# A change to a kernel

A Trainium2 kernel in Tile. Each change is traced through the code before it is run; then its result is given, and at the end why.

## The inputs

From the reference program:

~~~python
kernel_name = 'mk_conv_attn_hybrid_d2_conv_nhwc128_90e233'
def setup_inputs(seed: int = 0):
    np.random.seed(seed)
    _w = jnp.asarray
    def _rec_inputs():
        import jax
        import jax.numpy as jnp
        _gk = jax.random.key(seed)
        x = -0.0005207 + 1.001 * jax.random.normal(jax.random.fold_in(_gk, 1), (4, 32, 128, 128), jnp.float32)
        return x
    x = _rec_inputs()
    def _L0_conv_setup():
        import jax, jax.numpy as jnp
        import numpy as np
        R = 2
        key = jax.random.key(seed)
        k1, k2 = jax.random.split(key)
        x = jax.random.normal(k1, (4, 32, 128, 128), dtype=jnp.float32)
        gamma = jax.random.normal(k2, (1,), dtype=jnp.float32)
        return {'x': x, 'gamma': gamma}
    _L0_conv_all = _L0_conv_setup()
    _L0_conv_in = {k: v for k, v in _L0_conv_all.items() if k in ('gamma', )}
    del _L0_conv_all
    def _L1_attn_setup():
        import jax, jax.numpy as jnp
        import numpy as np
        B, N, D = (8, 8192, 128)
        H, KQ = (8, 64)
        key = jax.random.key(seed)
        k1, k2, k3, k4 = jax.random.split(key, 4)
        std = 0.02
        x = jax.random.normal(k1, (B, N, D), dtype=jnp.float32)
        Wk = jax.random.normal(k2, (H, KQ, D), dtype=jnp.float32) * std
        Wq = jax.random.normal(k3, (H, KQ, D), dtype=jnp.float32) * std
        Wv = jax.random.normal(k4, (H, D, D), dtype=jnp.float32) * std
        return {'x': x, 'Wk': Wk, 'Wq': Wq, 'Wv': Wv}
    _L1_attn_all = _L1_attn_setup()
    _L1_attn_in = {k: v for k, v in _L1_attn_all.items() if k in ('Wk', 'Wq', 'Wv', )}
    del _L1_attn_all
    def _L1_ffn_setup():
        import jax, jax.numpy as jnp
        import numpy as np
        B, N, D, C, E, K = (8, 8192, 128, 128, 8, 2)
        key = jax.random.key(seed)
        k0, k1, k2 = jax.random.split(key, 3)
        x = jax.random.normal(k0, (B, N, D), dtype=jnp.float32)
        router_w = jax.random.normal(k1, (D, E), dtype=jnp.float32) * 0.05
        router_b = jnp.zeros((E,), dtype=jnp.float32)
        expert_w = jax.random.normal(k2, (E, D, C), dtype=jnp.float32) * (1.0 / np.sqrt(D))
        expert_b = jnp.zeros((E, C), dtype=jnp.float32)
        return {'x': x, 'router_w': router_w, 'router_b': router_b, 'expert_w': expert_w, 'expert_b': expert_b}
    _L1_ffn_all = _L1_ffn_setup()
    _L1_ffn_in = {k: v for k, v in _L1_ffn_all.items() if k in ('router_w', 'router_b', 'expert_w', 'expert_b', )}
    del _L1_ffn_all
    return {
        "x": x,
        "L0_conv_gamma": _L0_conv_in["gamma"],
        "L1_attn_Wk": _L1_attn_in["Wk"],
        "L1_attn_Wq": _L1_attn_in["Wq"],
        "L1_attn_Wv": _L1_attn_in["Wv"],
        "L1_ffn_router_w": _L1_ffn_in["router_w"],
        "L1_ffn_router_b": _L1_ffn_in["router_b"],
        "L1_ffn_expert_w": _L1_ffn_in["expert_w"],
        "L1_ffn_expert_b": _L1_ffn_in["expert_b"],
    }
~~~

## The kernel

This version passes the check below.

~~~python
from contextlib import ExitStack
from itertools import chain
import concourse.bass as bass
import concourse.tile as tile
from concourse import mybir
from concourse.bass import ts
from concourse.masks import make_identity
from concourse._compat import with_exitstack
F32 = mybir.dt.float32
AF = mybir.ActivationFunctionType
ALU = mybir.AluOpType
AX = mybir.AxisListType
PSUM = bass.MemoryType.PSUM
@with_exitstack
def kernel_body(
    ctx: ExitStack,
    tc: tile.TileContext,
    x: bass.AP,
    gamma: bass.AP,
    wk: bass.AP,
    wq: bass.AP,
    wv: bass.AP,
    router_w: bass.AP,
    router_b: bass.AP,
    expert_w: bass.AP,
    expert_b: bass.AP,
    out: bass.AP,
):
    nc = tc.nc
    P = 128
    B, C, H, W = x.shape
    N = (H // 2) * (W // 2)
    NB = N // P
    CH = 512
    NCH = N // CH
    NJ = CH // P
    HW2 = W // 2
    KT = 32
    S = 32
    NH, KQ, D = wk.shape
    E = router_w.shape[1]
    const = ctx.enter_context(tc.tile_pool(name="const", bufs=1))
    xin = ctx.enter_context(tc.tile_pool(name="xin", bufs=2))
    qpool = ctx.enter_context(tc.tile_pool(name="qpool", bufs=5))
    npool = ctx.enter_context(tc.tile_pool(name="npool", bufs=11))
    big1 = ctx.enter_context(tc.tile_pool(name="big1", bufs=1))
    opool = ctx.enter_context(tc.tile_pool(name="opool", bufs=NCH + 2))
    ppool = ctx.enter_context(tc.tile_pool(name="ppool", bufs=5))
    fpool = ctx.enter_context(tc.tile_pool(name="fpool", bufs=2))
    gpool = ctx.enter_context(tc.tile_pool(name="gpool", bufs=3))
    work = ctx.enter_context(tc.tile_pool(name="work", bufs=2))
    stat = ctx.enter_context(tc.tile_pool(name="stat", bufs=2))
    ps_e = ctx.enter_context(tc.tile_pool(name="ps_e", bufs=2, space=PSUM))
    ps_o = ctx.enter_context(tc.tile_pool(name="ps_o", bufs=1, space=PSUM))
    ps_g = ctx.enter_context(tc.tile_pool(name="ps_g", bufs=1, space=PSUM))
    ps_t = ctx.enter_context(tc.tile_pool(name="ps_t", bufs=2, space=PSUM))
    ps_y = ctx.enter_context(tc.tile_pool(name="ps_y", bufs=2, space=PSUM))
    def psum_t(name):
        return ps_t.tile([P, CH], F32, tag="pt", name=name)
    ident = const.tile([P, P], F32, tag="ident", name="ident")
    make_identity(nc, ident)
    neg_half = const.tile([P, 1], F32, tag="neg_half", name="neg_half")
    nc.gpsimd.memset(neg_half, -0.5)
    ones = const.tile([P, 1], F32, tag="ones", name="ones")
    nc.gpsimd.memset(ones, 1.0)
    rank = const.tile([P, 1, E], F32, tag="rank", name="rank")
    for e in range(E):
        nc.gpsimd.memset(rank[:, :, e : e + 1], float(E - e))
    gam = const.tile([P, 1], F32, tag="gam", name="gam")
    rw_sb = const.tile([P, E], F32, tag="rw", name="rw_sb")
    rb_sb = const.tile([P, 1, E], F32, tag="rb", name="rb_sb")
    ew_sb = const.tile([P, E, D], F32, tag="ew", name="ew_sb")
    eb_sb = const.tile([E, D], F32, tag="eb", name="eb_sb")
    at_sb = const.tile([P, NH, D], F32, tag="at", name="at_sb")
    wvT = const.tile([P, NH * D], F32, tag="wvT", name="wvT")
    def pow_neg_half(dst, src):
        nc.gpsimd.tensor_tensor(dst, src, neg_half.to_broadcast(list(src.shape)), ALU.pow)
    def load_weights():
        nc.scalar.dma_start(gam, gamma.partition_broadcast(P))
        nc.scalar.dma_start(rb_sb[:, 0, :], router_b.partition_broadcast(P))
        nc.scalar.dma_start(rw_sb, router_w)
        nc.scalar.dma_start(eb_sb, expert_b)
        nc.scalar.dma_start(ew_sb, expert_w.rearrange("e d c -> d e c"))
    def setup_weights():
        raw = big1.tile([P, 3, NH, D], F32, tag="xn", name="raw_w")
        wk_sb, wq_sb, wv_sb = raw[:KQ, 0], raw[:KQ, 1], raw[:, 2]
        nc.scalar.dma_start(wk_sb, wk.rearrange("h k d -> k h d"))
        nc.scalar.dma_start(wq_sb, wq.rearrange("h k d -> k h d"))
        nc.scalar.dma_start(wv_sb, wv.rearrange("h e d -> e h d"))
        yield
        for g in range(NH // 4):
            pa = psum_t(f"pa_{g}")
            pv = psum_t(f"pv_{g}")
            for j in range(4):
                h = 4 * g + j
                nc.tensor.matmul(pa[:, ts(j, D)], wk_sb[:, h, :], wq_sb[:, h, :], start=True, stop=True)
                nc.tensor.transpose(pv[:, ts(j, D)], wv_sb[:, h, :], ident)
            nc.vector.tensor_copy(at_sb[:, 4 * g : 4 * g + 4, :], pa.rearrange("p (h d) -> p h d", d=D))
            nc.vector.tensor_copy(wvT[:, ts(g, CH)], pv)
            yield
    def tokens(ap, b):
        return ap[b].rearrange("c (s k r) w -> s r c k w", s=2, r=2)
    def load_tokens(dst, b, k0, nk):
        src = tokens(x, b)
        for s in range(2):
            for r1 in range(2):
                p0 = s * 64 + r1 * 32
                nc.sync.dma_start(dst[p0 : p0 + 32], src[s, r1, :, k0 : k0 + nk, :])
    def prep(b, kc, st):
        xx = xin.tile([P, 8, HW2, 2], F32, tag="xx", name=f"xx_{b}_{kc}")
        load_tokens(xx.rearrange("p k w r -> p k (w r)"), b, 8 * kc, 8)
        qT = qpool.tile([P, 2, NJ, P], F32, tag="qT", name=f"qT_{b}_{kc}")
        st.setdefault("qT", {})[2 * kc] = qT[:, 0]
        st["qT"][2 * kc + 1] = qT[:, 1]
        yield
        for g in range(2):
            pt = psum_t(f"ptq_{b}_{kc}_{g}")
            for jj in range(2):
                for r2 in range(2):
                    k = 4 * g + 2 * jj
                    nc.tensor.transpose(
                        pt[:, ts(2 * jj + r2, P)], xx[:, k : k + 2, :, r2].rearrange("p k w -> p (k w)"), ident
                    )
            nc.vector.tensor_copy(
                qT[:, :, 2 * g : 2 * g + 2, :].rearrange("p s j (r c) -> p (j r) s c", c=64),
                pt.rearrange("p (m s c) -> p m s c", s=2, c=64),
            )
            yield
        ss = stat.tile([P, 2 * NJ], F32, tag="ss", name=f"ss_{b}_{kc}")
        for s in range(2):
            sq = work.tile([P, NJ, P], F32, tag="sq", name=f"sq_{b}_{kc}_{s}", bufs=1)
            nc.vector.tensor_tensor(sq, qT[:, s], qT[:, s], ALU.mult)
            nc.vector.tensor_reduce(ss[:, ts(s, NJ)], sq, AX.X, ALU.add)
            yield
        rn = stat.tile([P, 2 * NJ, 1], F32, tag="rn", name=f"rn_{b}_{kc}")
        pow_neg_half(rn[:, :, 0], ss)
        yield
        for s in range(2):
            qs = work.tile([P, NJ, P], F32, tag="qs", name=f"qs_{b}_{kc}_{s}", bufs=2)
            nc.vector.tensor_tensor(qs, qT[:, s], rn[:, ts(s, NJ)].to_broadcast([P, NJ, P]), ALU.mult)
            pt = psum_t(f"ptn_{b}_{kc}_{s}")
            for j in range(NJ):
                nc.tensor.transpose(pt[:, ts(j, P)], qs[:, j, :], ident)
            qn = npool.tile([P, CH], F32, tag="qn", name=f"qn_{b}_{2 * kc + s}")
            nc.scalar.activation(qn, pt, AF.Copy)
            st.setdefault("qn", {})[2 * kc + s] = qn
            yield
    late = []
    def transposed_share(b, st, i, jc, G):
        pg = ps_g.tile([P, CH], F32, tag="pg", name=f"pg_{b}_{i}_{jc}")
        for ib in range(NJ):
            nc.tensor.matmul(
                pg, st["qT"][i][:, ib, :], G[:, ib].rearrange("p a j -> p (a j)"),
                start=(ib == 0), stop=(ib == NJ - 1),
            )
            if ib == NJ - 1:
                o = st["o"][jc].rearrange("p (j a c) -> p a j c", a=4, c=S)
                nc.vector.tensor_tensor(o, o, pg.rearrange("p (a j c) -> p a j c", a=4, c=S), ALU.add)
            yield
    def attend(b, st):
        qT, qn = st.setdefault("qT", {}), st.setdefault("qn", {})
        st["sums"] = sums = stat.tile([P, NB, NCH + 1], F32, tag="sums", name=f"sums_{b}")
        nc.gpsimd.memset(sums, 0.0)
        st["o"] = []
        for i in range(NCH):
            po = ps_o.tile([P, CH], F32, tag="po", name=f"po_{b}_{i}")
            pend = None
            col = None
            def values(pend, i=i, po=po):
                pr, t = pend
                nc.tensor.matmul(po, qT[t // NJ][:, t % NJ, :], pr, start=(t == 0), stop=(t == NJ * (i + 1) - 1))
            for jc in range(i + 1):
                off = jc < i
                if off:
                    F = fpool.tile([P, CH // S, NJ, S], F32, tag="F", name=f"F_{b}_{i}_{jc}")
                for j in range(NJ):
                    t = NJ * jc + j
                    pe = ps_e.tile([P, CH], F32, tag="pe", name=f"pe_{b}_{i}_{t}")
                    nc.tensor.matmul(pe, qn[jc][:, ts(j, P)], qn[i], start=True, stop=True)
                    pr = ppool.tile([P, CH], F32, tag="pr", name=f"pr_{b}_{i}_{t}")
                    nc.scalar.activation(pr, pe, AF.Exp, accum_out=sums[:, t, i : i + 1])
                    if pend is not None:
                        values(pend)
                    if off:
                        nc.vector.transpose(F[:, :, j, :], pr)
                        if t == 0:
                            col = work.tile([P, CH], F32, tag="col", name=f"col_{b}_{i}")
                        if t == 1:
                            nc.gpsimd.tensor_tensor(col, pend[0], pr, ALU.add)
                        elif t > 1:
                            nc.gpsimd.tensor_tensor(col, col, pr, ALU.add)
                    pend = (pr, t)
                    if late:
                        if next(late[0], "done") == "done":
                            late.pop(0)
                    yield
                if off:
                    G = gpool.tile([P, NJ, 4, P], F32, tag="G", name=f"G_{b}_{i}_{jc}")
                    blocks = F.rearrange("p (ib q) j c -> p q ib (j c)", q=4)
                    for a in range(4):
                        for q in range(4):
                            nc.sync.dma_start(G[ts(q, S), :, a, :], blocks[ts(a, S), q])
                    late.append(transposed_share(b, st, i, jc, G))
            values(pend)
            o = opool.tile([P, CH], F32, tag="o", name=f"o_{b}_{i}")
            nc.vector.tensor_copy(o, po)
            st["o"].append(o)
            if i > 0:
                pc = psum_t(f"pc_{b}_{i}")
                for j in range(NJ):
                    nc.tensor.matmul(pc[:, j : j + 1], col[:, ts(j, P)], ones, start=True, stop=True)
                nc.vector.tensor_copy(sums[:, ts(i, NJ), NCH], pc[:, :NJ])
    def finish_late():
        while late:
            for _ in late.pop(0):
                pass
    def close_attention(b, st):
        T = big1.tile([P, KT, D], F32, tag="T", name=f"T_{b}")
        st["T"] = T
        load_tokens(T, b, 0, KT)
        yield
        den = stat.tile([P, NB], F32, tag="den", name=f"den_{b}")
        nc.vector.tensor_reduce(den, st["sums"], AX.X, ALU.add)
        rd = stat.tile([P, NB], F32, tag="rd", name=f"rd_{b}")
        nc.vector.reciprocal(rd, den)
        nc.vector.tensor_scalar(rd, rd, gam, None, ALU.mult)
        yield
        for kc in range(NCH // 2):
            df = work.tile([P, 8, HW2, 2], F32, tag="df", name=f"df_{b}_{kc}", bufs=1)
            for s in range(2):
                ch = 2 * kc + s
                pb = psum_t(f"pbd_{b}_{ch}")
                for j in range(NJ):
                    blk = NJ * ch + j
                    nc.tensor.transpose(pb[:, ts(j, P)], rd[:, blk : blk + 1].to_broadcast([P, P]), ident)
                o = st["o"][ch]
                for r2 in range(2):
                    rows = slice(r2 * 64, r2 * 64 + 64)
                    nc.vector.tensor_tensor(
                        df[s * 64 : s * 64 + 64, :, :, r2],
                        o[rows].rearrange("p (k w) -> p k w", w=HW2),
                        pb[rows].rearrange("p (k w) -> p k w", w=HW2),
                        ALU.mult,
                    )
                yield
            tk = T[:, ts(kc, 8), :]
            nc.vector.tensor_tensor(tk, tk, df.rearrange("p k w r -> p k (w r)"), ALU.add)
            yield
    def norm_stats(T, nm):
        mv = stat.tile([P, KT, 2], F32, tag="mv", name=f"mv_{nm}")
        for g in range(KT // 8):
            bs = stat.tile([P, 8, 6], F32, tag="bs", name=f"bs_{nm}_{g}")
            for j in range(8):
                nc.vector.bn_stats(bs[:, j, :], T[:, 8 * g + j, :])
                nc.vector.bn_aggr(mv[:, 8 * g + j, :], bs[:, j, :])
            yield
        ve = stat.tile([P, KT], F32, tag="ve", name=f"ve_{nm}")
        nc.vector.tensor_scalar(ve, mv[:, :, 1], 1e-5, None, ALU.add)
        rs = stat.tile([P, KT], F32, tag="rs", name=f"rs_{nm}")
        pow_neg_half(rs, ve)
        return mv, rs
    def normalise(dst, T, k, mv, rs):
        nc.vector.tensor_scalar(dst, T[:, k, :], mv[:, k, 0:1], rs[:, k : k + 1], ALU.subtract, ALU.mult)
    def linear_attention(b, st):
        T = st["T"]
        mv, rs = yield from norm_stats(T, f"a{b}")
        xn = big1.tile([P, KT, D], F32, tag="xn", name=f"xn_{b}")
        pg = psum_t(f"pg_{b}")
        for g in range(KT // 4):
            for k in range(4 * g, 4 * g + 4):
                normalise(xn[:, k, :], T, k, mv, rs)
            for k in range(4 * g, 4 * g + 4):
                nc.tensor.matmul(pg[:, :D], xn[:, k, :], xn[:, k, :], start=(k == 0), stop=(k == KT - 1))
            yield
        gram = work.tile([P, D], F32, tag="gram", name=f"gram_{b}", bufs=1)
        nc.vector.tensor_copy(gram, pg[:, :D])
        yield
        gv = work.tile([P, NH, D], F32, tag="gv", name=f"gv_{b}", bufs=1)
        for g in range(NH // 4):
            py = ps_y.tile([P, CH], F32, tag="py", name=f"pgv_{b}_{g}")
            nc.tensor.matmul(py, gram, wvT[:, ts(g, CH)], start=True, stop=True)
            nc.vector.tensor_copy(gv[:, ts(g, 4), :], py.rearrange("p (h e) -> p h e", e=D))
            yield
        pm = psum_t(f"pm_{b}")
        for h in range(NH):
            nc.tensor.matmul(pm[:, :D], at_sb[:, h, :], gv[:, h, :], start=(h == 0), stop=(h == NH - 1))
        mat = work.tile([P, D], F32, tag="mat", name=f"mat_{b}", bufs=1)
        nc.vector.tensor_copy(mat, pm[:, :D])
        yield
        for g in range(KT // 4):
            pt = psum_t(f"ptx_{b}_{g}")
            for j in range(4):
                nc.tensor.transpose(pt[:, ts(j, P)], xn[:, 4 * g + j, :], ident)
            xnT = work.tile([P, CH], F32, tag="grp", name=f"xnT_{b}_{g}", bufs=3)
            nc.scalar.activation(xnT, pt, AF.Copy)
            yield
            pa = psum_t(f"pat_{b}_{g}")
            for j in range(4):
                nc.tensor.matmul(pa[:, ts(j, D)], xnT[:, ts(j, P)], mat, start=True, stop=True)
            tg = T[:, ts(g, 4), :]
            nc.vector.tensor_tensor(tg, tg, pa.rearrange("p (j d) -> p j d", d=D), ALU.add)
            yield
    def route(b, lg):
        sh = [P, KT, E]
        def wide(nm):
            return stat.tile(sh, F32, tag=nm, name=f"{nm}_{b}", bufs=1)
        def narrow(nm):
            return stat.tile([P, KT, 1], F32, tag=nm, name=f"{nm}_{b}", bufs=1)
        def top(nm, v):
            m, ms = narrow(f"m{nm}"), narrow(f"ms{nm}")
            oh = wide(f"oh{nm}")
            nc.vector.tensor_reduce(m, v, AX.X, ALU.max)
            nc.vector.tensor_tensor(oh, v, m.to_broadcast(sh), ALU.is_equal)
            nc.vector.tensor_tensor(oh, oh, rank.to_broadcast(sh), ALU.mult)
            nc.vector.tensor_reduce(ms, oh, AX.X, ALU.max)
            nc.vector.tensor_tensor(oh, oh, ms.to_broadcast(sh), ALU.is_equal)
            return m, oh
        mx, sm, dn = narrow("mx"), narrow("sm"), narrow("dn")
        pr, p2 = wide("prob"), lg
        nc.vector.tensor_reduce(mx, lg, AX.X, ALU.max)
        nc.vector.tensor_tensor(pr, lg, mx.to_broadcast(sh), ALU.subtract)
        nc.scalar.activation(pr, pr, AF.Exp)
        yield
        nc.vector.tensor_reduce(sm, pr, AX.X, ALU.add)
        nc.vector.reciprocal(sm, sm)
        nc.vector.tensor_tensor(pr, pr, sm.to_broadcast(sh), ALU.mult)
        m1, oh1 = top("1", pr)
        yield
        nc.vector.scalar_tensor_tensor(p2, oh1, -2.0, pr, ALU.mult, ALU.add)
        m2, oh2 = top("2", p2)
        yield
        nc.vector.tensor_tensor(dn, m1, m2, ALU.add)
        nc.vector.reciprocal(dn, dn)
        nc.vector.tensor_tensor(m1, m1, dn, ALU.mult)
        nc.vector.tensor_tensor(m2, m2, dn, ALU.mult)
        nc.vector.tensor_tensor(oh1, oh1, m1.to_broadcast(sh), ALU.mult)
        nc.vector.tensor_tensor(oh2, oh2, m2.to_broadcast(sh), ALU.mult)
        gate = stat.tile(sh, F32, tag="gate", name=f"gate_{b}")
        nc.vector.tensor_tensor(gate, oh1, oh2, ALU.add)
        yield
        return gate
    def experts(b, st):
        T = st["T"]
        mv, rs = yield from norm_stats(T, f"f{b}")
        xT = big1.tile([P, KT, P], F32, tag="xn", name=f"xT_{b}")
        lg = stat.tile([P, KT, E], F32, tag="lg", name=f"lg_{b}", bufs=1)
        for g in range(KT // 4):
            xg = work.tile([P, 4, D], F32, tag="grp", name=f"xg_{b}_{g}", bufs=3)
            for j in range(4):
                normalise(xg[:, j, :], T, 4 * g + j, mv, rs)
            pt = psum_t(f"ptf_{b}_{g}")
            for j in range(4):
                nc.tensor.transpose(pt[:, ts(j, P)], xg[:, j, :], ident)
            nc.scalar.activation(xT[:, ts(g, 4), :], pt.rearrange("p (j t) -> p j t", t=P), AF.Copy)
            yield
            pl = psum_t(f"pl_{b}_{g}")
            for j in range(4):
                nc.tensor.matmul(pl[:, ts(j, E)], xT[:, 4 * g + j, :], rw_sb, start=True, stop=True)
            nc.vector.tensor_tensor(
                lg[:, ts(g, 4), :],
                pl[:, : 4 * E].rearrange("p (j e) -> p j e", e=E),
                rb_sb.to_broadcast([P, 4, E]),
                ALU.add,
            )
            yield
        gate = yield from route(b, lg)
        dst = tokens(out, b)
        for g in range(KT // 4):
            pt = psum_t(f"ptg_{b}_{g}")
            for j in range(4):
                nc.tensor.transpose(pt[:E, ts(j, P)], gate[:, 4 * g + j, :], ident)
            gT = work.tile([E, CH], F32, tag="gT", name=f"gT_{b}_{g}", bufs=1)
            nc.vector.tensor_copy(gT, pt[:E, :])
            yield
            pb = psum_t(f"pbe_{b}_{g}")
            for j in range(4):
                nc.tensor.matmul(pb[:, ts(j, D)], gT[:, ts(j, P)], eb_sb, start=True, stop=True)
            acc = work.tile([P, 4, D], F32, tag="acc", name=f"acc_{b}_{g}", bufs=2)
            nc.vector.tensor_tensor(acc, T[:, ts(g, 4), :], pb.rearrange("p (j c) -> p j c", c=D), ALU.add)
            yield
            for j in range(4):
                k = 4 * g + j
                for half in range(E // 4):
                    py = ps_y.tile([P, CH], F32, tag="py", name=f"py_{b}_{k}_{half}")
                    nc.tensor.matmul(py, xT[:, k, :], ew_sb[:, ts(half, 4), :], start=True, stop=True)
                    for i in range(4):
                        e = 4 * half + i
                        nc.vector.scalar_tensor_tensor(
                            acc[:, j, :], py[:, ts(i, D)], gate[:, k, e : e + 1], acc[:, j, :], ALU.mult, ALU.add
                        )
                    yield
            for s in range(2):
                for r1 in range(2):
                    p0 = s * 64 + r1 * 32
                    nc.sync.dma_start(dst[s, r1, :, ts(g, 4), :], acc[p0 : p0 + 32])
    states = [{} for _ in range(B)]
    STEPS = NJ * NCH * (NCH + 1) // 2
    LAST = STEPS - NJ * NCH
    SIDE = 150
    first = prep(0, 0, states[0])
    next(first)
    load_weights()
    for _ in first:
        pass
    for b in range(B):
        streams = []
        if b == 0:
            for kc, begin, end in ((1, 0, 8), (2, 10, 26), (3, 30, 60)):
                streams.append((prep(0, kc, states[0]), begin, end, 9))
            streams.append((setup_weights(), 60, 70, 3))
        else:
            p = states[b - 1]
            work_left = chain(close_attention(b - 1, p), linear_attention(b - 1, p), experts(b - 1, p))
            streams.append((work_left, 4, 138, SIDE))
        if b + 1 < B:
            for kc, at in enumerate((96, 121, 128, 134)):
                streams.append((prep(b + 1, kc, states[b + 1]), at, at + 9, 9))
        done = [0] * len(streams)
        for t, _ in enumerate(attend(b, states[b])):
            for n, (steps, begin, end, count) in enumerate(streams):
                while t >= begin and done[n] * (end - begin) < (t + 1 - begin) * count:
                    next(steps, None)
                    done[n] += 1
        for steps, *_ in streams:
            for _ in steps:
                pass
    finish_late()
    last = states[B - 1]
    for _ in chain(close_attention(B - 1, last), linear_attention(B - 1, last), experts(B - 1, last)):
        pass
_INS = [
    "x",
    "L0_conv_gamma",
    "L1_attn_Wk",
    "L1_attn_Wq",
    "L1_attn_Wv",
    "L1_ffn_router_w",
    "L1_ffn_router_b",
    "L1_ffn_expert_w",
    "L1_ffn_expert_b",
]
_OUTS = [((4, 32, 128, 128), "float32")]
def kernel(**inputs):
    import numpy as _np
    import concourse.bacc as _bacc
    import concourse.tile as _tile
    from concourse import mybir as _mybir
    from concourse.bass_utils import run_bass_kernel_spmd as _run
    nc = _bacc.Bacc("TRN2", target_bir_lowering=False, num_devices=1)
    arrays, args = {}, []
    for name in _INS:
        a = _np.ascontiguousarray(inputs[name])
        arrays[f"in_{name}_dram"] = a
        args.append(nc.dram_tensor(f"in_{name}_dram", a.shape, _mybir.dt.from_np(a.dtype), kind="ExternalInput").ap())
    for i, (shape, dtype) in enumerate(_OUTS):
        dt = _mybir.dt.from_np(_np.dtype(dtype))
        args.append(nc.dram_tensor(f"out_{i}_dram", shape, dt, kind="ExternalOutput").ap())
    with _tile.TileContext(nc) as tc:
        kernel_body(tc, *args)
    r = _run(nc, [arrays], core_ids=[0])
    got = tuple(r.results[0][f"out_{i}_dram"] for i in range(len(_OUTS)))
    return got[0]
~~~

## The check

Each version is built for the chip and then run in the instruction-level simulator with its race detector on. The run must end, and the outputs must be finite and agree with the reference within bounds. A version can fail by a data race, a semaphore race, a deadlock, NaN or inf, wrong values, a read of memory that it has not written, or a refusal by the build. The simulator fills memory that was never written with NaN and refuses most reads of bytes that still belong to an earlier tile. Tile gives a tile its slot at its first write; tiles of one tag take their slots in the order in which the code first writes them, while other ready work may be reordered; a deadlock over slots is found when the kernel is built.

## Change 1, to the kernel above

~~~diff
--- before.py
+++ after.py
@@ -61,8 +61,6 @@
     make_identity(nc, ident)
     neg_half = const.tile([P, 1], F32, tag="neg_half", name="neg_half")
     nc.gpsimd.memset(neg_half, -0.5)
-    ones = const.tile([P, 1], F32, tag="ones", name="ones")
-    nc.gpsimd.memset(ones, 1.0)
     rank = const.tile([P, 1, E], F32, tag="rank", name="rank")
     for e in range(E):
         nc.gpsimd.memset(rank[:, :, e : e + 1], float(E - e))
@@ -153,19 +151,23 @@
                 pg, st["qT"][i][:, ib, :], G[:, ib].rearrange("p a j -> p (a j)"),
                 start=(ib == 0), stop=(ib == NJ - 1),
             )
+            junk = work.tile([P, CH], F32, tag="junk", name=f"junk_{b}_{i}_{jc}_{ib}")
+            nc.scalar.activation(
+                junk, G[:, ib].rearrange("p a j -> p (a j)"), AF.Copy,
+                accum_out=st["sums"][:, NJ * i + ib, NCH + jc : NCH + jc + 1],
+            )
             if ib == NJ - 1:
                 o = st["o"][jc].rearrange("p (j a c) -> p a j c", a=4, c=S)
                 nc.vector.tensor_tensor(o, o, pg.rearrange("p (a j c) -> p a j c", a=4, c=S), ALU.add)
             yield
     def attend(b, st):
         qT, qn = st.setdefault("qT", {}), st.setdefault("qn", {})
-        st["sums"] = sums = stat.tile([P, NB, NCH + 1], F32, tag="sums", name=f"sums_{b}")
+        st["sums"] = sums = stat.tile([P, NB, 2 * NCH], F32, tag="sums", name=f"sums_{b}")
         nc.gpsimd.memset(sums, 0.0)
         st["o"] = []
         for i in range(NCH):
             po = ps_o.tile([P, CH], F32, tag="po", name=f"po_{b}_{i}")
             pend = None
-            col = None
             def values(pend, i=i, po=po):
                 pr, t = pend
                 nc.tensor.matmul(po, qT[t // NJ][:, t % NJ, :], pr, start=(t == 0), stop=(t == NJ * (i + 1) - 1))
@@ -183,12 +185,6 @@
                         values(pend)
                     if off:
                         nc.vector.transpose(F[:, :, j, :], pr)
-                        if t == 0:
-                            col = work.tile([P, CH], F32, tag="col", name=f"col_{b}_{i}")
-                        if t == 1:
-                            nc.gpsimd.tensor_tensor(col, pend[0], pr, ALU.add)
-                        elif t > 1:
-                            nc.gpsimd.tensor_tensor(col, col, pr, ALU.add)
                     pend = (pr, t)
                     if late:
                         if next(late[0], "done") == "done":
@@ -205,11 +201,6 @@
             o = opool.tile([P, CH], F32, tag="o", name=f"o_{b}_{i}")
             nc.vector.tensor_copy(o, po)
             st["o"].append(o)
-            if i > 0:
-                pc = psum_t(f"pc_{b}_{i}")
-                for j in range(NJ):
-                    nc.tensor.matmul(pc[:, j : j + 1], col[:, ts(j, P)], ones, start=True, stop=True)
-                nc.vector.tensor_copy(sums[:, ts(i, NJ), NCH], pc[:, :NJ])
     def finish_late():
         while late:
             for _ in late.pop(0):
~~~

### Trace

1. The diff in order.
   - `ones` (const, one F32 per partition) and its memset go.
   - `transposed_share` gains a `junk` tile (work pool, `[P, CH]` F32, tag `junk`) and a ScalarE Copy of `G[:, ib]`. Its `accum_out` goes to `sums[:, NJ*i+ib, NCH+jc]`.
   - `sums` grows from `[P, NB, NCH+1]` to `[P, NB, 2*NCH]`.
   - The `col` variable, tile and GpSimd adds go.
   - The `pc` PSUM tile, its matmuls against `ones`, and the copy into `sums[..., NCH]` go.

2. Sizes. `x` is (4, 32, 128, 128), so N = 64*64 = 4096, NB = 32, NCH = 8 and NJ = 4. No remaining line names `ones` or `col`. The `pt` tag only loses one user per chunk with i > 0.

3. Does the new sum have the right meaning? `nc.vector.transpose(F[:, :, j, :], pr)` works on 32x32 blocks, so F[32a+r, blk, j, c] = pr_j[32a+c, 32blk+r]. The DMA sets G[32q+r, ib, a, 32j+c] = F[32a+r, 4ib+q, j, c]. Partition 32q+r of `G[:, ib]` is therefore token 128ib+32q+r of chunk i. Its 512 free elements are the 512 tokens of chunk jc. The free-dim sum is the missing column sum, and block NJ*i+ib is the right row.

4. Indices. First share i=1, jc=0: blocks 4 to 7, column 8. Middle share i=4, jc=2: blocks 16 to 19, column 10. Last share i=7, jc=6: blocks 28 to 31, column 14. The width is 16, so all are inside. Column 15 and unused slots keep 0.0 from the memset, so `den` meets no NaN.

5. Operands of the new instruction. G, `junk` and `sums` are in SBUF and F32. The Trainium skill's "ScalarE: Activation LUTs" page says that Copy is in every table set and that an accumulator output exists. The input view merges adjacent (a, j) dims into 512 contiguous elements. `junk` is written whole and never read, and G is fully written by its 16 DMAs first. The input is legal and initialised.

6. When are the new writes issued relative to the reader? Previously column NCH was written inside `attend`; now it is written by the delayed `late` generators. Each share takes five calls of `next`: four yields and one "done". Chunk i starts at step 2i(i+1), and share (i, jc) becomes available at step 2i(i+1)+4(jc+1).
   - i=1: steps 8 to 12. i=2: 16 to 25. i=3: 28 to 42. i=4: 44 to 63. i=5: 64 to 88.
   - i=6: available at 88, runs 89 to 118.
   - i=7: seven shares from 119 to 153.
   
   `attend` has 144 steps, so ten calls carry into the next batch as t = 0 to 9. Share jc=5 uses t = 0 to 4, and jc=6 uses t = 5 to 9.

7. When does `close_attention(b-1)` read `sums`? Its stream is `(work_left, 4, 138, SIDE)`. At t=4 the test `done*134 < 150` holds for done = 0 and 1, so two steps run. The second one issues `nc.vector.tensor_reduce(den, st["sums"], AX.X, ALU.add)`. The four accumulations of share (7, 6) are issued at t = 5 to 8, after it. Tile derives dependencies from traced order, so they become writes after the read. For b = 0, 1 and 2, `den` for blocks 28 to 31 lacks 512 of 4096 terms in column 14. The old code had no such dependence, since `pc` was copied before `attend` ended. Batch 3 is closed by `finish_late()`. This is a finite value error of roughly an eighth in those denominators; how far it moves the output depends on gamma and the small averaged values.

8. Slot lifetimes. `sums` has two slots and its late writers finish at t=8 of the next batch, before the batch after that asks for the slot. `junk` has two slots whose only user is ScalarE. G gains a ScalarE reader beside TensorE, and Tile's release of G waits for both. No cycle appears.

9. Space, since the pools look full. Bytes per partition after the change:
   - const: ident 512, neg_half 4, rank 32, gam 4, rw 32, rb 32, ew 4096, eb 512, at 4096, wvT 4096 = 13416.
   - xin 2*4096 = 8192; qpool 5*4096 = 20480; npool 11*2048 = 22528.
   - big1: xn 16384 + T 16384 = 32768; opool 10*2048 = 20480; ppool 5*2048 = 10240.
   - fpool 2*8192 = 16384; gpool 3*8192 = 24576.
   - work: sq 2048, qs 4096, junk 4096, df 4096, gram 512, gv 4096, mat 512, grp 6144, gT 2048, acc 4096 = 31744.
   - stat: ss 64, rn 64, sums 4096, den 256, rd 256, mv 512, bs 384, ve 256, rs 256, prob/oh1/oh2 3072, lg 1024, seven narrow tiles 896, gate 2048 = 13184.
   
   Total: 13416 + 8192 + 20480 + 22528 + 32768 + 20480 + 10240 + 16384 + 24576 + 31744 + 13184 = 213992.

10. Against the limit. The Trainium skill's "SBUF — State Buffer" page gives 224 KiB active less 16 KiB of descriptor scratch: 229376 - 16384 = 212992. The new total exceeds it by 1000 bytes before any padding. Was the old total under it? Old `sums` was 2*1152 = 2304 and `ones` was 4, giving 213992 - 1792 + 4 = 212204, or 788 bytes below the page's approximate 212992. Rounding the small const tiles up to 32 bytes adds 84 bytes to the old total, which still fits. `junk` exactly replaces `col` at 4096, so the wider `sums` is what crosses the line.

11. All pools are entered on one `ExitStack` and stay live together, so no two share bytes. The excess holds on every schedule and is met during the build, before the ordering fault of step 7 can show. The page gives the usable size as approximate, which leaves some doubt; if the build had slightly more room, late denominators would be the next fault. The forecast is a refusal for lack of SBUF space.

Verdict before the run: the build refuses it (chance of passing: 6 in 100).

### Result

The version was refused by the build.

~~~text
ValueError: Not enough space for pool "stat" with 12.875 kb per partition, max_allocated=0 in MemoryType.SB. There was 11.6875 kb per partition left
  Pool allocated at kernel.py:52
  line 450, in kernel: kernel_body(tc, *args)
~~~

## Trying a fix

Steps 9 and 10 found it: pool "stat" needs 12.875 kb (13184 bytes), 11.6875 kb is left. Row chunk i leaves columns below i free, so jc can hold the late sums at width NCH. Step 7's early `den` read needs starting after t = 8.

~~~diff
--- before.py
+++ after.py
@@ -155,5 +155,5 @@
             nc.scalar.activation(
                 junk, G[:, ib].rearrange("p a j -> p (a j)"), AF.Copy,
-                accum_out=st["sums"][:, NJ * i + ib, NCH + jc : NCH + jc + 1],
+                accum_out=st["sums"][:, NJ * i + ib, jc : jc + 1],
             )
             if ib == NJ - 1:
@@ -163,5 +163,5 @@
     def attend(b, st):
         qT, qn = st.setdefault("qT", {}), st.setdefault("qn", {})
-        st["sums"] = sums = stat.tile([P, NB, 2 * NCH], F32, tag="sums", name=f"sums_{b}")
+        st["sums"] = sums = stat.tile([P, NB, NCH], F32, tag="sums", name=f"sums_{b}")
         nc.gpsimd.memset(sums, 0.0)
         st["o"] = []
@@ -403,5 +403,5 @@
             p = states[b - 1]
             work_left = chain(close_attention(b - 1, p), linear_attention(b - 1, p), experts(b - 1, p))
-            streams.append((work_left, 4, 138, SIDE))
+            streams.append((work_left, 9, 138, SIDE))
         if b + 1 < B:
             for kc, at in enumerate((96, 121, 128, 134)):
~~~

Two `sums` slots shrink by 2048 bytes together, so "stat" needs 10.875 kb of the 11.6875 kb left. Exp writes columns from a row's own chunk upward and the shares those below, so none collide. The last share accumulates at t = 8 and `den` is read at t = 9. Old `o` slots are still read well before chunk 2 needs one at t = 24. The remaining risk is the Copy with `accum_out`, which has not run yet. Chance of passing: 88 in 100.

The patched version passed the check.

The run confirms that the patched version builds and passes; it was not run on a chip. The patch cures both the excess space and the early read by program order. It issues the first closing work at t = 9 in place of t = 4. The try asks for a start after t = 8, which is one step stricter than needed: `attend` issues the last accumulation of step 8 before its `yield`, and the streams run after that `yield`, so a start of 8 would order the read too. Calling `finish_late()` after each batch's `attend` loop would also order the read. No run tested the later start alone, so its need in the check is not proven.

## Why change 1 failed

The deciding rule is per-partition SBUF capacity: without `offset=`, every tag takes its size times its slots, and pools that are open together share no bytes. The Trainium skill's "SBUF — State Buffer" page gives about 208 KiB usable. The old `NCH + 1` columns kept the pool inside it. The second rule is that Tile orders a write and a read as the code issues them. Before the change, `attend` itself filled the last column before it ended.

On a chip. The build refuses this version, so no program exists and nothing reaches a chip.

The trace in hindsight. The forecast of a refusal was right, and steps 9 and 10 decided it. Step 10's excess of 1000 bytes was stated before padding; the message gives 1216. The result settles the doubt in step 11 about the approximate limit.

The ordering fault of step 7 was never run by itself. Its count holds: with the start at 4, `den` is read at t = 4, while share (7, 6) accumulates at t = 5 to 8. The patched version starts closing at t = 9, behind those writes. Its pass agrees with step 8's finding of no cycle, though for narrower `sums` and the later start.

To carry over. When a change widens or adds a tile and SBUF is nearly full, add up every pool in bytes, counting each tag without `offset=` times its slots, and compare with the usable size. Where a generator's writes are delayed past the end of its loop, also count the step at which the reader is issued.
